# A change to a kernel

A Trainium2 kernel in raw Bass. Each change is traced through the code before it is run; then its result is given, and at the end why.

## The inputs

From the reference program:

~~~python
kernel_name = 'mk_gnn_resnorm_d4_gnn_r64_39b743'
~~~

The reference program's inputs, by name, type and shape:

~~~text
x: float32 [50000, 128]
src: int32 [25000]
dst: int32 [25000]
edge_weight: float32 [25000]
edge_weight1: float32 [25000, 1]
L0_gnn_W_edge: float32 [257, 128]
L0_gnn_b_edge: float32 [128]
L0_gnn_W_node: float32 [256, 128]
L0_gnn_b_node: float32 [128]
L1_gnn_q_w0: float32 [128, 128]
L1_gnn_q_b0: float32 [128]
L1_gnn_k_w0: float32 [128, 128]
L1_gnn_k_b0: float32 [128]
L1_gnn_v_w0: float32 [128, 128]
L1_gnn_v_b0: float32 [128]
L1_gnn_s_w0: float32 [128, 128]
L1_gnn_s_b0: float32 [128]
L1_gnn_q_w1: float32 [128, 128]
L1_gnn_q_b1: float32 [128]
L1_gnn_k_w1: float32 [128, 128]
L1_gnn_k_b1: float32 [128]
L1_gnn_v_w1: float32 [128, 128]
L1_gnn_v_b1: float32 [128]
L1_gnn_s_w1: float32 [128, 128]
L1_gnn_s_b1: float32 [128]
L2_gnn_W_l: float32 [128, 128]
L2_gnn_b_l: float32 [128]
L2_gnn_W_r: float32 [128, 128]
L2_gnn_b_r: float32 [128]
L2_gnn_W_e: float32 [1, 128]
L2_gnn_att: float32 [4, 32]
L2_gnn_bias: float32 [128]
L2_gnn_ln_w: float32 [128]
L2_gnn_ln_b: float32 [128]
L3_gnn_W: float32 [128, 128]
~~~

## The kernel

This version passes the check below. Parts that the changes do not touch are left out, as marked.

~~~python
from contextlib import ExitStack
import concourse.bass as bass
from concourse import mybir
from concourse.alu_op_type import AluOpType as ALU
F32 = mybir.dt.float32
BF16 = mybir.dt.bfloat16
I32 = mybir.dt.int32
U8 = mybir.dt.uint8
ACT = mybir.ActivationFunctionType
AX_X = mybir.AxisListType.X
P = 128
NODES, EDGES = 50000, 25000
# ... lines 13 to 27 left out
        self.slot = c % 2
        self.half = i + (c - c % 2) // 2
# ... lines 30 to 48 left out
def wait(eng, sem, value):
    if not (isinstance(value, int) and value <= 0):
        eng.wait_ge(sem, value)
def quarters(ap):
    return [ap[:, P * j:P * (j + 1)] for j in range(TILE // P)]
# ... lines 54 to 70 left out
def setup(nc, io, h):
    with ExitStack() as ctx:
        ctx.enter_context(nc.cleanup_on_exit())
        sem = lambda name: nc.alloc_semaphore(name)
# ... lines 75 to 207 left out
def norm_scale(nc, act, h, g, a, b, var, lnv, rstd, var_ready, lnv_ready, rstd_ready, out_ready):
    act.wait_ge(var_ready, g.n + 1)
    wait(act, rstd_ready, g.n)
    nc.scalar.activation(lnv[:, 4 * a:4 * b], var[:, g.slot, 4 * a:4 * b], ACT.Ln, bias=h.eps[:, :],
                         scale=1.0 / P).then_inc(lnv_ready, 1)
    act.wait_ge(lnv_ready, g.n + 1)
    wait(act, out_ready, g.n - 1)
    nc.scalar.activation(rstd[:, g.slot, 4 * a:4 * b], lnv[:, 4 * a:4 * b], ACT.Exp,
                         scale=-0.5).then_inc(rstd_ready, 1)
def norm_apply(nc, dve, t, g, a, b, cen, rstd, xo, rstd_ready, out_ready, node_stored, edge_stored):
    dve.wait_ge(rstd_ready, g.n + 1)
    free_of_stores(dve, t, g, a, b, node_stored, edge_stored)
    scale = rstd[:, g.slot, 4 * a:4 * b].rearrange("p (b o) -> p b o", o=1).to_broadcast([P, 4 * (b - a), P])
    nc.vector.tensor_tensor(by_row(xo[:, g.slot, a:b, :].rearrange("p b n -> p (b n)")),
                            by_row(cen[:, g.slot, a:b, :].rearrange("p b n -> p (b n)")),
                            scale, ALU.mult).then_inc(out_ready, 1)
def free_of_stores(eng, t, g, a, b, node_stored, edge_stored):
    if a == 0:
        wait(eng, node_stored[g.slot], 16 * g.half)
    if b == 3:
        e = Tile(g.i, g.c - 1)
        wait(eng, edge_stored[e.slot], 16 * e.half)
def store_group(sp, g, a, b, t, table, xo, out_ready, node_stored, edge_stored):
    if not g:
        return
    sp.wait_ge(out_ready, g.n + 1)
    if a == 0:
        sp.dma_start(node_rows(table, g.n), xo[:, g.slot, 0:2, :]).then_inc(node_stored[g.slot], 16)
    if b == 3:
        e = Tile(g.i, g.c - 1)
        sp.dma_start(edge_rows(table, e.n), by_row(xo[:, g.slot, 2, :])).then_inc(edge_stored[e.slot], 16)
def all_stored(sp, node_stored, edge_stored):
    for s in range(2):
        sp.wait_ge(node_stored[s], 16 * STEPS // 2)
        sp.wait_ge(edge_stored[s], 16 * STEPS // 2)
def layer0(nc, io, h):
    with ExitStack() as ctx:
        ctx.enter_context(nc.cleanup_on_exit())
        sem = lambda name: nc.alloc_semaphore("e_" + name)
        sb = lambda name, shape, dt=F32: ctx.enter_context(nc.sbuf_tensor(name, shape, dt))
        bank = lambda name: ctx.enter_context(nc.psum_tensor(name, [P, TILE], F32))
# ... lines 249 to 253 left out
        xn, xnT = sb("xn", [P, 2, 2, TILE]), sb("xnT", [P, 2, 2, TILE])
# ... lines 255 to 258 left out
        var, lnv, rstd = sb("var", [P, 2, 12]), sb("lnv", [P, 12]), sb("rstd", [P, 2, 12])
# ... lines 260 to 263 left out
        psE = [bank(f"psE{k}") for k in range(2)]
        src_landed, dst_landed, node_landed, erow_landed, found_landed, node_stored, edge_stored = [
            [sem(f"{n}{s}") for s in range(2)] for n in
            ("src_landed", "dst_landed", "node_landed", "erow_landed", "found_landed", "node_stored", "edge_stored")]
        (starts, ix_ready, found_kept, turned, turned_sb, erow_zero, z_ready, z01_ready, msg_ready, red_ready,
         yn_ready, ye_ready, yn01_ready, ye01_ready, lrn_ready, lre_ready, tn_ready, te_ready,
         en_ready, ee_ready, cn_ready, ce_ready, sq_ready, var_ready, lnv_ready, rstd_ready, out_ready) = map(sem, (
# ... lines 271 to 276 left out
        def _(pool):
            def step(t):
                now, last = t.tile(0), t.tile(1)
                if now:
                    s = now.slot
                    wait(pool, found_landed[s], 128 * now.half)
                    wait(pool, src_landed[s], 64 * now.half)
                    wait(pool, dst_landed[s], 64 * now.half)
# ... lines 285 to 298 left out
                if last:
                    pool.wait_ge(found_landed[last.slot], 128 * (last.half + 1))
# ... lines 301 to 305 left out
        def _(sp):
            sp.wait_ge(erow_zero, 1)
            def step(t):
                now, (g, a, b) = t.tile(0), t.group(2)
                if now:
                    s = now.slot
                    wait(sp, turned, 4 * now.n - 4)
                    sp.dma_start(xn[:, s, :, :], node_rows(x0, now.n)).then_inc(node_landed[s], 16)
# ... lines 314 to 319 left out
        def _(pe):
            def turn(k, now, rows, landed, count):
                pe.wait_ge(landed, count)
                wait(pe, turned_sb, 4 * now.n + k - 1)
                for o, x in zip(quarters(psT[k % 2]), quarters(rows)):
                    ins = nc.tensor.transpose(o, x, h.w["ident"][:, :])
                ins.then_inc(turned, 1)
            def centred(dst, src):
                for o, x in zip(quarters(dst), quarters(src)):
                    ins = nc.tensor.matmul(o, x, h.w["center"][:, :], start=True, stop=True)
                return ins
            def step(t):
                now, last = t.tile(0), t.tile(1)
                if now:
# ... lines 334 to 337 left out
                    turn(3, now, xn[:, s, 1, :], node_landed[s], 16 * (now.half + 1))
# ... lines 339 to 344 left out
                if now:
                    pe.wait_ge(turned_sb, 4 * now.n + 2)
                    pe.wait_ge(erow_landed[s], 16 * (now.half + 1))
# ... lines 348 to 352 left out
                    for b in range(2):
                        pe.wait_ge(turned_sb, 4 * now.n + 3 + b)
# ... lines 355 to 358 left out
                        nc.tensor.matmul(psY[b][:, :], h.w["w_node"][:, :], xnT[:, s, b, :],
                                         start=True, stop=True).then_inc(yn_ready, 1)
                if last:
                    pe.wait_ge(te_ready, last.n + 1)
                    wait(pe, cn_ready, 2 * last.n + 1)
                    centred(psE[0], tT[:, 2, :]).then_inc(ee_ready, 1)
                if now:
                    for b in range(2):
# ... lines 367 to 371 left out
                        centred(psE[b], tT[:, b, :]).then_inc(en_ready, 1)
            run_steps(pe, 1, step)
        @block.scalar
        def _(act):
            nc.scalar.preload_act_table_set(LN_EXP)
            def step(t):
                now, last, (g, a, b) = t.tile(0), t.tile(1), t.group(1)
                if now:
                    s = now.slot
                    for k, dst in enumerate((xsT[:, s, :], xdT[:, s, :], xnT[:, s, 0, :], xnT[:, s, 1, :])):
# ... lines 382 to 388 left out
                        nc.scalar.activation(dst, psT[k % 2][:, :], ACT.Copy).then_inc(turned_sb, 1)
                if last:
                    act.wait_ge(ye_ready, last.n + 1)
                    wait(act, lre_ready, last.n)
                    nc.scalar.activation(y01[:, 2, :], psY[0][:, :], ACT.Identity, bias=h.x01b_node[:, :],
                                         scale=0.01).then_inc(ye01_ready, 1)
                if g:
                    norm_scale(nc, act, h, g, a, b, var, lnv, rstd, var_ready, lnv_ready, rstd_ready, out_ready)
                if now:
                    act.wait_ge(z_ready, now.n + 1)
                    wait(act, msg_ready, now.n)
                    nc.scalar.activation(z01[:, :], psZ[:, :], ACT.Identity, bias=h.x01b_edge[:, :],
                                         scale=0.01).then_inc(z01_ready, 1)
                    for k in range(2):
                        act.wait_ge(yn_ready, 2 * now.n + 1 + k)
                        wait(act, lrn_ready, 2 * now.n - 1 + k)
                        nc.scalar.activation(y01[:, k, :], psY[k][:, :], ACT.Identity, bias=h.x01b_node[:, :],
                                             scale=0.01).then_inc(yn01_ready, 1)
                g, a, b = t.group(0)
                if g:
                    wait(act, out_ready, g.n - 1)
                if last:
                    act.wait_ge(ee_ready, last.n + 1)
                    nc.scalar.activation(cen[:, g.slot, 2, :], psE[0][:, :], ACT.Copy).then_inc(ce_ready, 1)
                if now:
                    for k in range(2):
                        act.wait_ge(en_ready, 2 * now.n + 1 + k)
                        nc.scalar.activation(cen[:, g.slot, k, :], psE[k][:, :], ACT.Copy).then_inc(cn_ready, 1)
                if g:
# ... lines 418 to 421 left out
                    wait(act, var_ready, g.n)
# ... lines 423 to 425 left out
        def _(dve):
            nc.vector.memset(erow[:, :, :], 0.0).then_inc(erow_zero, 1)
            def step(t):
                now, last, (g, a, b) = t.tile(0), t.tile(1), t.group(1)
                if g:
                    norm_sum(nc, dve, g, a, b, sq, var, sq_ready, var_ready, rstd_ready)
# ... lines 432 to 442 left out
                if last:
                    dve.wait_ge(lre_ready, last.n + 1)
                    wait(dve, ee_ready, last.n)
                    nc.vector.tensor_tensor(tT[:, 2, :], lr[:, 2, :], xdT[:, last.slot, :],
                                            ALU.add).then_inc(te_ready, 1)
                if now:
# ... lines 449 to 452 left out
                    nc.vector.tensor_tensor_scan(red[:, s, :], h.cont[:, bass.ds(now.n * TILE, TILE)], msg[:, :],
                                                 first, ALU.mult, ALU.add).then_inc(red_ready, 1)
# ... lines 455 to 459 left out
                    for k in range(2):
                        dve.wait_ge(lrn_ready, 2 * now.n + 1 + k)
                        wait(dve, en_ready, 2 * now.n - 1 + k)
                        nc.vector.tensor_tensor(tT[:, k, :], lr[:, k, :], xnT[:, s, k, :], ALU.add).then_inc(tn_ready, 1)
                if g:
                    norm_apply(nc, dve, t, g, a, b, cen, rstd, xo, rstd_ready, out_ready, node_stored, edge_stored)
            run_steps(dve, 2, step)
def gather_pair(nc, pool, h, now, table, ix, ix_ready, starts, xs, xd, src_landed, dst_landed, turned, per_step):
    s = now.slot
    wait(pool, src_landed[s], 64 * now.half)
    wait(pool, dst_landed[s], 64 * now.half)
# ... lines 471 to 474 left out
    for k, (rows, landed) in enumerate(((xs, src_landed), (xd, dst_landed))):
        for j in range(4):
            at = bass.IndirectOffsetOnAxis(ap=ix[:, s, 4 * k + j:4 * k + j + 1], axis=0)
            pool.indirect_dma_start(out=quarters(rows[:, s, :])[j], out_offset=None, in_=table,
                                    in_offset=at).then_inc(landed[s], 16)
def conv(nc, io, h, layer):
    with ExitStack() as ctx:
        ctx.enter_context(nc.cleanup_on_exit())
        tag = f"c{layer}_"
        sem = lambda name: nc.alloc_semaphore(tag + name)
        sb = lambda name, shape, dt=F32: ctx.enter_context(nc.sbuf_tensor(tag + name, shape, dt))
        bank = lambda name: ctx.enter_context(nc.psum_tensor(tag + name, [P, TILE], F32))
        table, result = (io["x1"], io["h1"]) if layer == 0 else (io["h1"], io["x2"])
        w_q, w_k, w_v = (h.w[f"{k}{layer}"] for k in "qkv")
        w_s = h.w["s0"] if layer == 0 else h.s1c
        to_rows = h.w["ident"] if layer == 0 else h.w["center"]
        s_bias = h.s_b0 if layer == 0 else h.s_b1c
        b_q, b_k, b_v = h.col(f"q_b{layer}"), h.col(f"k_b{layer}"), h.b_vs[:, layer:layer + 1]
# ... lines 493 to 495 left out
        xn, xnT = sb("xn", [P, 2, 2, TILE]), sb("xnT", [P, 2, 2, TILE])
        q, kq = sb("q", [P, TILE]), sb("kq", [P, TILE])
        m = sb("m", [P, 2, TILE + 1])
        drop, dropm, c, u, p = (sb(n, [P, TILE]) for n in ("drop", "dropm", "c", "u", "p"))
        pv, den, num = sb("pv", [P, TILE]), sb("den", [P, 2, TILE]), sb("num", [P, 2, TILE])
        lnd, rden, agg = (sb(n, [P, TILE]) for n in ("lnd", "rden", "agg"))
        pre, xo = sb("pre", [P, 2, 3, TILE]), sb("xo", [P, 2, 3, TILE])
        xe = None if layer else sb("xe", [P, 2, TILE])
        x1r = sb("x1r", [P, 2, 3, TILE]) if layer else None
        sq = sb("sq", [P, 3, TILE]) if layer else None
        var, lnv, rstd = sb("var", [P, 2, 12]), sb("lnv", [P, 12]), sb("rstd", [P, 2, 12])
        psT = [bank(f"psT{k}") for k in range(2)]
        psQ, psV, psA = bank("psQ"), bank("psV"), bank("psA")
        psE = [bank(f"psE{k}") for k in range(3)]
        src_landed, dst_landed, node_landed, x1n_landed, x1e_landed, node_stored, edge_stored = [
            [sem(f"{n}{s}") for s in range(2)] for n in
            ("src_landed", "dst_landed", "node_landed", "x1n_landed", "x1e_landed", "node_stored", "edge_stored")]
        (starts, starts_sp, ix_ready, turned, turned_sb, q_ready, q_sb, k_ready, v_ready, kq_ready, a_ready, carry_ready, m_ready,
         drop_ready, dropm_ready, c_ready, u_ready, p_ready, pv_ready, den_ready, num_ready, lnd_ready, rden_ready,
         agg_ready, en_ready, ee_ready, oute_ready, pren_ready, pree_ready, sq_ready, var_ready, lnv_ready, rstd_ready,
         out_ready) = map(sem, (
             "starts", "starts_sp", "ix_ready", "turned", "turned_sb", "q_ready", "q_sb", "k_ready", "v_ready", "kq_ready", "a_ready",
             "carry_ready", "m_ready", "drop_ready", "dropm_ready", "c_ready", "u_ready", "p_ready", "pv_ready",
             "den_ready", "num_ready", "lnd_ready", "rden_ready", "agg_ready", "en_ready", "ee_ready", "oute_ready",
             "pren_ready", "pree_ready", "sq_ready", "var_ready", "lnv_ready", "rstd_ready", "out_ready"))
# ... lines 521 to 528 left out
        def _(sp):
            def step(t):
                now, last, (g, a, b) = t.tile(0), t.tile(1), t.group(2)
                if now:
                    s = now.slot
                    wait(sp, turned, 4 * now.n - 4)
                    sp.dma_start(xn[:, s, :, :], node_rows(table, now.n)).then_inc(node_landed[s], 16)
                if layer:
                    u0 = t.group(0)[0]
                    if u0:
                        wait(sp, pren_ready, 2 * u0.n - 2)
# ... lines 540 to 542 left out
                    if now:
                        sp.dma_start(x1r[:, u0.slot, 0:2, :], node_rows(io["x1"], now.n)).then_inc(x1n_landed[now.slot], 16)
                    if last:
                        sp.dma_start(by_row(x1r[:, u0.slot, 2, :]),
                                     edge_rows(io["x1"], last.n)).then_inc(x1e_landed[last.slot], 16)
                if layer:
                    store_group(sp, g, a, b, t, result, xo, out_ready, node_stored, edge_stored)
                    return
                if last:
                    sp.wait_ge(out_ready, last.n + 1)
                    sp.dma_start(node_rows(result, last.n), xo[:, last.slot, 0:2, :]).then_inc(node_stored[last.slot], 16)
                old = t.tile(3)
                if old:
                    sp.wait_ge(oute_ready, old.n + 1)
                    sp.dma_start(edge_rows(result, old.n), by_row(xe[:, old.slot, :])).then_inc(edge_stored[old.slot], 16)
            run_steps(sp, 3, step)
            all_stored(sp, node_stored, edge_stored)
        @block.tensor
        def _(pe):
            def turn(k, now, rows, landed, count):
                pe.wait_ge(landed, count)
                wait(pe, turned_sb, 4 * now.n + k - 1)
# ... lines 565 to 597 stand in the diff
                    for o, x, y in zip(quarters(psE[2]), quarters(agg), quarters(xdT[:, last.slot, :])):
                        nc.tensor.matmul(o, x, to_rows[:, :], start=True, stop=False)
                        ins = nc.tensor.matmul(o, y, w_s[:, :], start=False, stop=True)
                    ins.then_inc(ee_ready, 1)
            run_steps(pe, 1, step)
        @block.scalar
        def _(act):
            nc.scalar.preload_act_table_set(LN_EXP)
            def step(t):
                now, last, old, (g, a, b) = t.tile(0), t.tile(1), t.tile(2), t.group(1)
                if now:
                    s = now.slot
                    for k, dst in enumerate((xsT[:, s, :], xdT[:, s, :])):
                        act.wait_ge(turned, 4 * now.n + k + 1)
                        if k == 0:
                            wait(act, v_ready, now.n - 1)
                        else:
                            wait(act, ee_ready, now.n - 1)
                        nc.scalar.activation(dst, psT[k][:, :], ACT.Copy).then_inc(turned_sb, 1)
                if layer and g:
                    if a == 0:
                        act.wait_ge(pren_ready, 2 * g.n + 2)
                    if b == 3:
# ... lines 621 to 630 stand in the diff
                    nc.scalar.activation(c[:, :], dropm[:, :], ACT.Exp).then_inc(c_ready, 1)
                    act.wait_ge(u_ready, last.n + 1)
# ... lines 633 to 648 stand in the diff
                    nc.scalar.activation(lnd[:, :], den[:, last.slot, :], ACT.Ln).then_inc(lnd_ready, 1)
                    act.wait_ge(lnd_ready, last.n + 1)
                    wait(act, agg_ready, last.n)
                    nc.scalar.activation(rden[:, :], lnd[:, :], ACT.Exp, scale=-1.0).then_inc(rden_ready, 1)
                if now and not layer:
                    act.wait_ge(pren_ready, 2 * now.n + 2)
                    wait(act, node_stored[s], 16 * now.half)
                    nc.scalar.activation(xo[:, s, 0:2, :], pre[:, s, 0:2, :], ACT.Relu).then_inc(out_ready, 1)
            run_steps(act, 2, step)
        @block.vector
        def _(dve):
            nc.vector.memset(m[:, 0, 0:1], 0.0).then_inc(carry_ready, 1)
            def step(t):
                now, last, (g, a, b) = t.tile(0), t.tile(1), t.group(1)
                if last:
                    s = last.slot
                    dve.wait_ge(a_ready, last.n + 1)
                    dve.wait_ge(carry_ready, last.n + 1)
                    here = bass.ds(last.n * TILE, TILE)
                    nc.vector.tensor_tensor_scan(m[:, s, 1:TILE + 1], h.far[:, here], psA[:, :], m[:, s, 0:1],
                                                 ALU.add, ALU.max).then_inc(m_ready, 1)
                    dve.wait_ge(m_ready, last.n + 1)
# ... lines 671 to 678 left out
                                                   op0=ALU.min, op1=ALU.add).then_inc(dropm_ready, 1)
                    wait(dve, drop_ready, last.n)
                    nc.vector.tensor_copy(m[:, 1 - s, 0:1], m[:, s, TILE:TILE + 1]).then_inc(carry_ready, 1)
                if layer and g:
                    norm_sum(nc, dve, g, a, b, sq, var, sq_ready, var_ready, rstd_ready)
                if last:
                    dve.wait_ge(p_ready, last.n + 1)
                    wait(dve, num_ready, last.n)
                    nc.vector.scalar_tensor_tensor(out=pv[:, :], in0=psV[:, :], scalar=b_v, in1=p[:, :],
                                                   op0=ALU.add, op1=ALU.mult).then_inc(pv_ready, 1)
                    first = isinstance(last.n, int) and last.n == 0
                    dve.wait_ge(c_ready, last.n + 1)
                    wait(dve, lnd_ready, last.n - 1)
                    wait(dve, den_ready, last.n)
                    nc.vector.tensor_tensor_scan(den[:, s, :], c[:, :], p[:, :],
                                                 0.0 if first else den[:, 1 - s, TILE - 1:TILE],
                                                 ALU.mult, ALU.add).then_inc(den_ready, 1)
                    dve.wait_ge(pv_ready, last.n + 1)
                    wait(dve, agg_ready, last.n - 1)
                    wait(dve, num_ready, last.n)
                    nc.vector.tensor_tensor_scan(num[:, s, :], c[:, :], pv[:, :],
                                                 0.0 if first else num[:, 1 - s, TILE - 1:TILE],
# ... lines 701 to 706 stand in the diff
                        dve.wait_ge(en_ready, 2 * now.n + 1 + k)
# ... lines 708 to 724 stand in the diff
                    for k in range(a, b):
                        if k < 2:
                            dve.wait_ge(en_ready, 2 * now.n + 1 + k)
                            dve.wait_ge(x1n_landed[now.slot], 16 * (now.half + 1))
                        else:
                            dve.wait_ge(ee_ready, last.n + 1)
                            dve.wait_ge(x1e_landed[last.slot], 16 * (last.half + 1))
                        nc.vector.tensor_tensor(pre[:, g.slot, k, :], psE[k][:, :], x1r[:, g.slot, k, :],
                                                ALU.add).then_inc(pren_ready if k < 2 else pree_ready, 1)
            run_steps(dve, 2 if layer else 1, step)
def layer2(nc, io, h):
    with ExitStack() as ctx:
        ctx.enter_context(nc.cleanup_on_exit())
        sem = lambda name: nc.alloc_semaphore("g_" + name)
        sb = lambda name, shape, dt=F32: ctx.enter_context(nc.sbuf_tensor("g_" + name, shape, dt))
        bank = lambda name: ctx.enter_context(nc.psum_tensor("g_" + name, [P, TILE], F32))
        table = io["x2"]
        ix = sb("ix", [P, 2, 8], I32)
        xs, xd = sb("xs", [P, 2, TILE]), sb("xd", [P, 2, TILE])
        xsT, xdT = sb("xsT", [P, 2, TILE]), sb("xdT", [P, 2, TILE])
        xn, xnT = sb("xn", [P, 2, 2, TILE]), sb("xnT", [P, 2, 2, TILE])
        erow = sb("erow", [P, 2, TILE])
# ... lines 747 to 751 left out
        den, num = sb("den", [P, 2, TILE]), sb("num", [P, 2, TILE])
        rden, agg = sb("rden", [P, TILE]), sb("agg", [P, TILE])
# ... lines 754 to 757 left out
        var, lnv, rstd = ([sb(f"{n}{k}", [P, 12]) for k in range(3)] for n in ("var", "lnv", "rstd"))
        psT = [bank(f"psT{k}") for k in range(2)]
        psZ, psY, psV, psS, psA, psE = (bank(n) for n in ("psZ", "psY", "psV", "psS", "psA", "psE"))
        psF, psG = (psE, psT[1], psT[0]), (psT[1], psT[0], psE)
        (src_landed, dst_landed, node_landed, erow_landed, far_landed, x2n_landed, x2e_landed, node_stored,
         edge_stored, out_stored) = [[sem(f"{n}{s}") for s in range(2)] for n in (
             "src_landed", "dst_landed", "node_landed", "erow_landed", "far_landed", "x2n_landed", "x2e_landed",
             "node_stored", "edge_stored", "out_stored")]
        (starts, starts_sp, ix_ready, turned, turned_sb, erow_zero, z_ready, zs_ready, z02_ready, zs02_ready, zl_ready, zsl_ready,
         y_ready, v_ready, s_ready, a_ready, as_ready, lself_ready, top_ready, carry_ready, m_ready, drop_ready,
         dropm_ready, u_ready, us_ready, c_ready, p_ready, ps_ready, both_ready, pv_ready, pvs_ready, ptot_ready,
         den_ready, num_ready, lnd_ready, rden_ready, agg_ready, gn_ready, ge_ready, en_ready, ee_ready, pre1n_ready,
         pre1e_ready, n1_ready, n1n_turned, n1e_turned, affn_ready, affe_ready, fn_ready, fe_ready, pre2n_ready,
         pre2e_ready, x3_ready, x4_ready) = map(sem, (
             "starts", "starts_sp", "ix_ready", "turned", "turned_sb", "erow_zero", "z_ready", "zs_ready", "z02_ready",
             "zs02_ready", "zl_ready", "zsl_ready", "y_ready", "v_ready", "s_ready", "a_ready", "as_ready",
             "lself_ready", "top_ready", "carry_ready", "m_ready", "drop_ready", "dropm_ready", "u_ready", "us_ready",
             "c_ready", "p_ready", "ps_ready", "both_ready", "pv_ready", "pvs_ready", "ptot_ready", "den_ready",
             "num_ready", "lnd_ready", "rden_ready", "agg_ready", "gn_ready", "ge_ready", "en_ready", "ee_ready",
             "pre1n_ready", "pre1e_ready", "n1_ready", "n1n_turned", "n1e_turned", "affn_ready", "affe_ready",
             "fn_ready", "fe_ready", "pre2n_ready", "pre2e_ready", "x3_ready", "x4_ready"))
        sq_ready, var_ready, lnv_ready, rstd_ready = ([sem(f"{n}{k}") for k in range(3)] for n in (
            "sq_ready", "var_ready", "lnv_ready", "rstd_ready"))
        block = ctx.enter_context(nc.Block())
        @block.gpsimd
        def _(pool):
            def step(t):
                now, old, (g, a, _) = t.tile(0), t.tile(2), t.group(4)
# ... lines 786 to 788 left out
                if old:
                    pool.wait_ge(m_ready, old.n + 1)
                    pool.wait_ge(lself_ready, old.n + 1)
                    wait(pool, ps_ready, old.n)
                    nc.gpsimd.tensor_tensor(us[:, :], lself[:, :], m[:, old.slot, 1:TILE + 1],
                                            ALU.subtract).then_inc(us_ready, 1)
                    pool.wait_ge(ps_ready, old.n + 1)
                    pool.wait_ge(p_ready, old.n + 1)
                    wait(pool, den_ready, old.n)
                    nc.gpsimd.tensor_tensor(both[:, :], p[:, :], ps[:, :], ALU.add).then_inc(both_ready, 1)
                if g and a == 0:
                    pool.wait_ge(rstd_ready[2], g.n + 1)
                    pool.wait_ge(x3_ready, g.n + 1)
                    wait(pool, out_stored[g.slot], 16 * g.half)
                    nc.gpsimd.tensor_tensor(by_row(x4o[:, g.slot, :, :].rearrange("p b n -> p (b n)")),
                                            by_row(x3o[:, g.slot, 0:2, :].rearrange("p b n -> p (b n)")),
                                            rstd[2][:, 0:8].rearrange("p (b o) -> p b o", o=1).to_broadcast([P, 8, P]),
                                            ALU.mult).then_inc(x4_ready, 1)
            run_steps(pool, 4, step)
        @block.sync
        def _(sp):
            sp.wait_ge(erow_zero, 1)
            def step(t):
                now, last, (g0, _, _), (g2, a2, b2), (g3, a3, b3) = (
                    t.tile(0), t.tile(1), t.group(0), t.group(3), t.group(4))
                if now:
                    s = now.slot
                    wait(sp, turned, 4 * now.n - 4)
                    sp.dma_start(xn[:, s, :, :], node_rows(table, now.n)).then_inc(node_landed[s], 16)
# ... lines 818 to 834 left out
                store_group(sp, g2, a2, b2, t, io["x3"], x3o, x3_ready, node_stored, edge_stored)
# ... lines 836 to 839 left out
            all_stored(sp, node_stored, edge_stored)
# ... lines 841 to 843 left out
        def _(pe):
            def turned_rows(dst, src):
                for o, x in zip(quarters(dst), quarters(src)):
                    ins = nc.tensor.transpose(o, x, h.w["ident"][:, :])
                return ins
            def centred(dst, src):
                for o, x in zip(quarters(dst), quarters(src)):
                    ins = nc.tensor.matmul(o, x, h.w["center"][:, :], start=True, stop=True)
                return ins
            def step(t):
                now, last, (g, a, b) = t.tile(0), t.tile(1), t.group(1)
                before, _, before_b = t.group(2)
                if now:
                    s = now.slot
                    for k, (rows, landed) in enumerate(((xs, src_landed), (xd, dst_landed))):
                        pe.wait_ge(landed[s], 64 * (now.half + 1))
                        wait(pe, pre1n_ready, 2 * now.n - k)
                        turned_rows(psT[k], rows[:, s, :]).then_inc(turned, 1)
                    pe.wait_ge(turned_sb, 4 * now.n + 2)
                    pe.wait_ge(erow_landed[s], 16 * (now.half + 1))
# ... lines 864 to 870 left out
                    pe.wait_ge(node_landed[s], 16 * (now.half + 1))
                    for k in range(2):
                        turned_rows(psT[k], xn[:, s, k, :]).then_inc(turned, 1)
# ... lines 874 to 876 left out
                    for k, (ps_, read) in enumerate(((psZ, zl_ready), (psY, zsl_ready))):
                        pe.wait_ge(turned_sb, 4 * now.n + 3 + k)
                        pe.wait_ge(read, now.n + 1)
                        nc.tensor.matmul(ps_[:, :], h.w["w_l"][:, :], xnT[:, s, k, :],
                                         start=True, stop=True).then_inc(y_ready, 1)
                    pe.wait_ge(lself_ready, now.n + 1)
                    nc.tensor.matmul(psA[:, :], h.att_m[:, :], zl[:, :], start=True, stop=True).then_inc(a_ready, 1)
# ... lines 884 to 887 left out
                if g:
                    pe.wait_ge(n1_ready, g.n + 1)
                    for k in range(a, b):
# ... lines 891 to 894 left out
                        else:
                            if now:
                                pe.wait_ge(turned_sb, 4 * now.n + 3 + k)
# ... lines 898 to 907 left out
                if now:
                    for k in range(2):
# ... lines 910 to 914 left out
                        centred(psG[k], gT[:, k, :]).then_inc(en_ready, 1)
                if last:
                    pe.wait_ge(ge_ready, last.n + 1)
                    pe.wait_ge(pre2n_ready, 2 * g.n + 1)
                    centred(psG[2], gT[:, 2, :]).then_inc(ee_ready, 1)
            run_steps(pe, 2, step)
        @block.scalar
        def _(act):
            nc.scalar.preload_act_table_set(LN_EXP)
            def step(t):
                now, last = t.tile(0), t.tile(1)
                (g1, a1, b1), (g2, a2, b2), (g3, a3, b3) = (t.group(k) for k in (1, 2, 3))
                if now:
                    s = now.slot
                    for k, dst in enumerate((xsT[:, s, :], xdT[:, s, :])):
                        act.wait_ge(turned, 4 * now.n + k + 1)
                        wait(act, v_ready if k == 0 else s_ready, now.n - 1)
                        nc.scalar.activation(dst, psT[k][:, :], ACT.Copy).then_inc(turned_sb, 1)
                if g1:
# ... lines 934 to 937 left out
                    wait(act, var_ready[0], g1.n)
                    nc.scalar.activation(sq1[:, a1:b1, :], pre1[:, a1:b1, :], ACT.Square).then_inc(sq_ready[0], 1)
                if now:
                    for ps_, ready, count_ready, bias, dst, read in (
# ... lines 942 to 945 left out
                        nc.scalar.activation(dst[:, :], ps_[:, :], ACT.Identity, bias=bias[:, :],
                                             scale=0.2).then_inc(count_ready, 1)
                nc.scalar.preload_act_table_set(LN_EXP)
                if last:
                    act.wait_ge(dropm_ready, last.n + 1)
                    wait(act, num_ready, last.n)
# ... lines 952 to 959 left out
                if now:
                    for k in range(2):
                        act.wait_ge(turned, 4 * now.n + k + 3)
                        wait(act, y_ready, 2 * now.n - 3 + k)
                        nc.scalar.activation(xnT[:, s, k, :], psT[k][:, :], ACT.Copy).then_inc(turned_sb, 1)
                for k, g, a, b, used, eps in ((0, g1, a1, b1, n1_ready, h.eps), (1, g2, a2, b2, x3_ready, h.eps),
                                              (2, g3, a3, min(b3, 2), x4_ready, h.eps4)):
                    if g and a < b:
                        act.wait_ge(var_ready[k], g.n + 1)
                        wait(act, rstd_ready[k], g.n)
                        nc.scalar.activation(lnv[k][:, 4 * a:4 * b], var[k][:, 4 * a:4 * b], ACT.Ln,
                                             bias=eps[:, :], scale=1.0 / P).then_inc(lnv_ready[k], 1)
                        act.wait_ge(lnv_ready[k], g.n + 1)
                        wait(act, used, g.n)
                        nc.scalar.activation(rstd[k][:, 4 * a:4 * b], lnv[k][:, 4 * a:4 * b], ACT.Exp,
                                             scale=-0.5).then_inc(rstd_ready[k], 1)
                if last:
                    act.wait_ge(den_ready, last.n + 1)
                    wait(act, agg_ready, last.n)
                    nc.scalar.activation(rden[:, :], den[:, last.slot, :], ACT.Ln,
                                         bias=h.den_eps[:, :]).then_inc(lnd_ready, 1)
                    act.wait_ge(lnd_ready, last.n + 1)
                    nc.scalar.activation(rden[:, :], rden[:, :], ACT.Exp, scale=-1.0).then_inc(rden_ready, 1)
# ... lines 983 to 992 left out
                if now:
                    for k, ps_ in enumerate((psZ, psY)):
                        act.wait_ge(y_ready, 2 * now.n + 1 + k)
                        wait(act, en_ready, 2 * now.n - 1 + k)
                        nc.scalar.activation(gT[:, k, :], ps_[:, :], ACT.Gelu, bias=h.bl_out[:, :],
                                             scale=1.0 / (1.0 + DEN_EPS)).then_inc(gn_ready, 1)
                if last:
                    act.wait_ge(agg_ready, last.n + 1)
                    wait(act, ee_ready, last.n)
                    nc.scalar.activation(gT[:, 2, :], agg[:, :], ACT.Gelu, bias=h.col("g_bias")).then_inc(ge_ready, 1)
                if g2 and a2 == 0:
                    act.wait_ge(x3_ready, g2.n + 1)
                    wait(act, var_ready[2], g2.n)
                    nc.scalar.activation(sq3[:, :, :], x3o[:, g2.slot, 0:2, :], ACT.Square).then_inc(sq_ready[2], 1)
                if g1:
# ... lines 1008 to 1011 left out
                    wait(act, var_ready[1], g1.n)
# ... lines 1013 to 1015 left out
        def _(dve):
            def sums(k, g, a, b, sq):
                if g and a < b:
                    dve.wait_ge(sq_ready[k], g.n + 1)
                    wait(dve, rstd_ready[k], g.n)
                    nc.vector.tensor_reduce(var[k][:, 4 * a:4 * b], by_row(sq[:, a:b, :].rearrange(
                        "p b n -> p (b n)")), AX_X, ALU.add).then_inc(var_ready[k], 1)
            nc.vector.memset(erow[:, :, :], 0.0).then_inc(erow_zero, 1)
            nc.vector.memset(m[:, 0, 0:1], 0.0).then_inc(carry_ready, 1)
            def scaled(k, g, dst, src, a, b, ready):
                dve.wait_ge(rstd_ready[k], g.n + 1)
                scale = rstd[k][:, 4 * a:4 * b].rearrange("p (b o) -> p b o", o=1).to_broadcast([P, 4 * (b - a), P])
                nc.vector.tensor_tensor(by_row(dst.rearrange("p b n -> p (b n)")),
                                        by_row(src.rearrange("p b n -> p (b n)")), scale, ALU.mult).then_inc(ready, 1)
            def step(t):
                now, last = t.tile(0), t.tile(1)
                (g0, a0, b0), (g1, a1, b1), (g2, a2, b2), (g3, a3, b3) = (t.group(k) for k in range(4))
                if last:
                    s = last.slot
                    dve.wait_ge(a_ready, last.n + 1)
# ... lines 1036 to 1064 left out
                if now:
                    dve.wait_ge(as_ready, now.n + 1)
                    dve.wait_ge(far_landed[now.slot], 16 * (now.half + 1))
# ... lines 1068 to 1071 left out
                if last:
                    dve.wait_ge(p_ready, last.n + 1)
                    wait(dve, ptot_ready, last.n)
                    nc.vector.scalar_tensor_tensor(out=pv[:, :], in0=psV[:, :], scalar=h.col("b_l"), in1=p[:, :],
                                                   op0=ALU.add, op1=ALU.mult).then_inc(pv_ready, 1)
# ... lines 1077 to 1128 left out
def layer3(nc, io, h):
    with ExitStack() as ctx:
        ctx.enter_context(nc.cleanup_on_exit())
        sem = lambda name: nc.alloc_semaphore("f_" + name)
        sb = lambda name, shape, dt=F32: ctx.enter_context(nc.sbuf_tensor("f_" + name, shape, dt))
        bank = lambda name: ctx.enter_context(nc.psum_tensor("f_" + name, [P, TILE], F32))
# ... lines 1135 to 1140 left out
        var, lnv, rstd = sb("var", [P, 4]), sb("lnv", [P, 4]), sb("rstd", [P, 4])
        xo = sb("xo", [P, 2, TILE])
        psT = [bank(f"psT{k}") for k in range(2)]
        psY, psE = bank("psY"), bank("psE")
# ... lines 1145 to 1152 left out
        def _(pool):
            def step(t):
                now, old = t.tile(0), t.tile(2)
# ... lines 1156 to 1187 left out
        def _(pe):
            def step(t):
                now, last = t.tile(0), t.tile(1)
                if now:
# ... lines 1192 to 1194 left out
                    for o, x in zip(quarters(psT[s]), quarters(xs[:, s, :])):
                        ins = nc.tensor.transpose(o, x, h.w["ident"][:, :])
# ... lines 1197 to 1202 left out
                    for o, x in zip(quarters(psE), quarters(reluT)):
                        ins = nc.tensor.matmul(o, x, h.w["center"][:, :], start=True, stop=True)
# ... lines 1205 to 1269 left out
        h.avg = square("avg")
# ... lines 1271 to 1343 left out
~~~

## The check

Each version is built for the chip and then run in the instruction-level simulator with its race detector on. The run must end, and the outputs must be finite and agree with the reference within bounds. A version can fail by a data race, a semaphore race, a deadlock, NaN or inf, wrong values, a read of memory that it has not written, or a refusal by the build. The simulator fills memory that was never written with NaN and refuses most reads of bytes that still belong to an earlier tile.

## Change 1, to the kernel above

~~~diff
--- before.py
+++ after.py
@@ -565,33 +565,34 @@
                 for o, x in zip(quarters(psT[k % 2]), quarters(rows)):
                     ins = nc.tensor.transpose(o, x, h.w["ident"][:, :])
                 ins.then_inc(turned, 1)
+            def own_rows(now, k):
+                pe.wait_ge(turned_sb, 4 * now.n + 3 + k)
+                wait(pe, pren_ready, 2 * now.n - 1 + k)
+                for o, x in zip(quarters(psE[k]), quarters(xnT[:, now.slot, k, :])):
+                    ins = nc.tensor.matmul(o, x, w_s[:, :], start=True, stop=not layer)
+                    if layer:
+                        ins = nc.tensor.matmul(o, h.avg[:, :], s_bias[:, :], start=False, stop=True)
+                ins.then_inc(en_ready, 1)
             def step(t):
                 now, last = t.tile(0), t.tile(1)
                 if now:
                     s = now.slot
                     turn(0, now, xs[:, s, :], src_landed[s], 64 * (now.half + 1))
                     turn(1, now, xd[:, s, :], dst_landed[s], 64 * (now.half + 1))
-                    turn(2, now, xn[:, s, 0, :], node_landed[s], 16 * (now.half + 1))
-                    turn(3, now, xn[:, s, 1, :], node_landed[s], 16 * (now.half + 1))
                     pe.wait_ge(turned_sb, 4 * now.n + 2)
                     wait(pe, kq_ready, now.n)
                     nc.tensor.matmul(psQ[:, :], w_q[:, :], xdT[:, s, :], start=True, stop=True).then_inc(q_ready, 1)
-                    for k in range(2):
-                        pe.wait_ge(turned_sb, 4 * now.n + 3 + k)
-                        wait(pe, pren_ready, 2 * now.n - 1 + k)
-                        for o, x in zip(quarters(psE[k]), quarters(xnT[:, s, k, :])):
-                            ins = nc.tensor.matmul(o, x, w_s[:, :], start=True, stop=not layer)
-                            if layer:
-                                ins = nc.tensor.matmul(o, h.avg[:, :], s_bias[:, :], start=False, stop=True)
-                        ins.then_inc(en_ready, 1)
+                    turn(2, now, xn[:, s, 0, :], node_landed[s], 16 * (now.half + 1))
+                    turn(3, now, xn[:, s, 1, :], node_landed[s], 16 * (now.half + 1))
                     pe.wait_ge(q_sb, now.n + 1)
                     nc.tensor.matmul(psQ[:, :], w_k[:, :], xsT[:, s, :], start=True, stop=True).then_inc(k_ready, 1)
                     wait(pe, pv_ready, now.n)
                     nc.tensor.matmul(psV[:, :], w_v[:, :], xsT[:, s, :], start=True, stop=True).then_inc(v_ready, 1)
-                if now:
+                    own_rows(now, 0)
                     pe.wait_ge(kq_ready, now.n + 1)
                     wait(pe, u_ready, now.n)
                     nc.tensor.matmul(psA[:, :], h.w["heads8"][:, :], kq[:, :], start=True, stop=True).then_inc(a_ready, 1)
+                    own_rows(now, 1)
                 if last:
                     pe.wait_ge(agg_ready, last.n + 1)
                     wait(pe, pree_ready if layer else oute_ready, last.n)
@@ -621,10 +622,6 @@
                         act.wait_ge(pree_ready, g.n)
                     wait(act, var_ready, g.n)
                     nc.scalar.activation(sq[:, a:b, :], pre[:, g.slot, a:b, :], ACT.Square).then_inc(sq_ready, 1)
-                if old and not layer:
-                    act.wait_ge(ee_ready, old.n + 1)
-                    wait(act, edge_stored[old.slot], 16 * old.half)
-                    nc.scalar.activation(xe[:, old.slot, :], psE[2][:, :], ACT.Relu).then_inc(oute_ready, 1)
                 if last:
                     act.wait_ge(dropm_ready, last.n + 1)
                     wait(act, num_ready, last.n)
@@ -633,16 +630,20 @@
                     wait(act, pv_ready, last.n)
                     wait(act, den_ready, last.n)
                     nc.scalar.activation(p[:, :], u[:, :], ACT.Exp).then_inc(p_ready, 1)
-                if layer and g:
-                    norm_scale(nc, act, h, g, a, b, var, lnv, rstd, var_ready, lnv_ready, rstd_ready, out_ready)
-                if now:
+                if old and not layer:
+                    act.wait_ge(ee_ready, old.n + 1)
+                    wait(act, edge_stored[old.slot], 16 * old.half)
+                    nc.scalar.activation(xe[:, old.slot, :], psE[2][:, :], ACT.Relu).then_inc(oute_ready, 1)
+                if now:
+                    act.wait_ge(q_ready, now.n + 1)
+                    wait(act, kq_ready, now.n)
+                    nc.scalar.activation(q[:, :], psQ[:, :], ACT.Identity, bias=b_q).then_inc(q_sb, 1)
                     for k in range(2):
                         act.wait_ge(turned, 4 * now.n + k + 3)
                         wait(act, en_ready, 2 * now.n - 3 + k)
                         nc.scalar.activation(xnT[:, s, k, :], psT[k][:, :], ACT.Copy).then_inc(turned_sb, 1)
-                    act.wait_ge(q_ready, now.n + 1)
-                    wait(act, kq_ready, now.n)
-                    nc.scalar.activation(q[:, :], psQ[:, :], ACT.Identity, bias=b_q).then_inc(q_sb, 1)
+                if layer and g:
+                    norm_scale(nc, act, h, g, a, b, var, lnv, rstd, var_ready, lnv_ready, rstd_ready, out_ready)
                 if last:
                     act.wait_ge(den_ready, last.n + 1)
                     wait(act, rden_ready, last.n)
@@ -701,6 +702,17 @@
                                                  ALU.mult, ALU.add).then_inc(num_ready, 1)
                 if layer and g:
                     norm_apply(nc, dve, t, g, a, b, pre, rstd, xo, rstd_ready, out_ready, node_stored, edge_stored)
+                if now:
+                    dve.wait_ge(k_ready, now.n + 1)
+                    dve.wait_ge(q_sb, now.n + 1)
+                    wait(dve, a_ready, now.n)
+                    nc.vector.scalar_tensor_tensor(out=kq[:, :], in0=psQ[:, :], scalar=b_k, in1=q[:, :],
+                                                   op0=ALU.add, op1=ALU.mult).then_inc(kq_ready, 1)
+                if last:
+                    dve.wait_ge(rden_ready, last.n + 1)
+                    dve.wait_ge(num_ready, last.n + 1)
+                    wait(dve, ee_ready, last.n)
+                    nc.vector.tensor_tensor(agg[:, :], num[:, last.slot, :], rden[:, :], ALU.mult).then_inc(agg_ready, 1)
                 if now and not layer:
                     wait(dve, out_ready, now.n - 1)
                     for k in range(2):
@@ -708,17 +720,6 @@
                         nc.vector.tensor_tensor(by_row(pre[:, now.slot, k, :]), by_row(psE[k][:, :]),
                                                 s_bias[:, :].rearrange("p (o f) -> p o f", o=1).to_broadcast([P, 4, P]),
                                                 ALU.add).then_inc(pren_ready, 1)
-                if now:
-                    dve.wait_ge(k_ready, now.n + 1)
-                    dve.wait_ge(q_sb, now.n + 1)
-                    wait(dve, a_ready, now.n)
-                    nc.vector.scalar_tensor_tensor(out=kq[:, :], in0=psQ[:, :], scalar=b_k, in1=q[:, :],
-                                                   op0=ALU.add, op1=ALU.mult).then_inc(kq_ready, 1)
-                if last:
-                    dve.wait_ge(rden_ready, last.n + 1)
-                    dve.wait_ge(num_ready, last.n + 1)
-                    wait(dve, ee_ready, last.n)
-                    nc.vector.tensor_tensor(agg[:, :], num[:, last.slot, :], rden[:, :], ALU.mult).then_inc(agg_ready, 1)
                 g, a, b = t.group(0)
                 if g and layer:
                     wait(dve, out_ready, g.n - 1)
~~~

### Trace

1. The hunks, in order.
 - PE in `conv`: adds `own_rows(now, k)`, which writes `psE[k]` from `xnT` and increments `en_ready`. `turn(2)` and `turn(3)` (`psT[0]`, `psT[1]`, `turned`) move after the `w_q` matmul. Own rows 0 goes after the `w_v` matmul and own rows 1 after the `psA` matmul.
 - ACT, first part: the layer 0 `xe` Relu (`psE[2]`, `oute_ready`) leaves its place ahead of the `last` block.
 - ACT, second part: that Relu lands after the `p` Exp. The `q` activation moves ahead of the two `xnT` copies, and `norm_scale` moves after them.
 - DVE: `kq` and `agg` move ahead of the layer 0 `pre` adds. They still follow `norm_apply`.

2. `psT` banks. Does a later turn overwrite a bank that ACT still reads? The wait is `wait(pe, turned_sb, 4 * now.n + k - 1)`. ACT still increments `turned_sb` in the order xs, xd, xn0, xn1.
 - Tile 0: `turn(2)` needs 1 (the xs copy out of `psT[0]`) and `turn(3)` needs 2.
 - Tile 1: `turn(0)` needs 3 (the xn0 copy of tile 0) and `turn(1)` needs 4.
 - Tile 7: 27, 28, 29, 30, the same pattern.
 
 The `turned` increments also keep their order, so the ACT waits `4n+1` to `4n+4` name the same turns. SP's `4n-4` still means that all of tile n-2 is turned.

3. `psQ`. The writer of q waits `kq_ready >= n`, so DVE has read tile n-1's key. The `w_k` matmul waits `q_sb >= n+1`, after ACT's read. DVE waits for both `k_ready` and `q_sb`. With only `turn(2)` and `turn(3)` in between, no wait is lost. The SBUF tile `q` is rewritten behind `wait(act, kq_ready, now.n)`.

4. Can PE and ACT block each other around the moved turns? At tile n, ACT copies xs and xd, and PE then issues the q matmul and turns 2 and 3. Those turns need only `node_landed` and `turned_sb` 4n+1 and 4n+2. ACT reaches `q_ready` after `c`, `p` and the `xe` Relu, then copies xn0 and xn1 on `turned` 4n+3 and 4n+4. PE's next wait is `q_sb >= n+1`, and both turns precede it. Up to these copies ACT therefore needs nothing that PE issues after that wait.

5. `xnT` and `psE[0..1]`. Own rows k waits `turned_sb` 4n+3+k, exactly its copy. The copy into slot s waits `en_ready` 2n-3+k, the rows of tile n-2: tile 2 needs 1 and 2, tile 7 needs 11 and 12. `en_ready` still rises k=0, then k=1. The bank wait `pren_ready` 2n-1+k is tile n-1's DVE read: 1 and 2 at tile 1, 13 and 14 at tile 7. At tile 0 the values are -1 and 0, which `wait` skips.
 
 Own rows 0 and 1 are now separated by a matmul into `psA`, another bank. In each `psE` bank the start/stop pair for a quarter finishes before the next quarter's start. The Trainium skill's PSUM page says a `first_mm` clears bits and not data, so finished quarters stay intact.

6. `psA` and `psV`. Does the DVE read of `psV` still follow its write? DVE waits `a_ready >= last.n+1` at its step start, and the `w_v` matmul precedes the `psA` matmul on PE. The Trainium skill's TensorE page states that matmuls complete in program order. The overwrite of `psV` waits `pv_ready >= n`, and that of `psA` waits `u_ready >= n`. The producer of `u` is in omitted lines, which the diff does not touch.

7. The moved `xe` Relu, layer 0. At step n, ACT waits `ee_ready >= n-1`, which PE raises at the end of step n-1. PE's own wait there is `oute_ready >= n-2`, raised by ACT in step n-1 after `p`. That `p` depends on DVE work started by `a_ready` n-1 from PE step n-2. At step n=5: ACT needs `ee_ready` 4 from PE step 4, which needs `oute_ready` 3 from ACT step 4, which needs `ee_ready` 3 from PE step 3. The chain descends, so no cycle closes. `psE[2]` is still rewritten only after the Relu, and `xe` still waits `edge_stored`.

8. `norm_scale` after `q` and `xnT`, layer 1. DVE's `norm_apply` waits `rstd_ready >= g.n+1` and stands before `kq`. Could ACT then wait on something behind `kq`? Ahead of `norm_scale` ACT now needs `q_ready` n+1 (PE needs only `kq_ready` n), `turned` up to 4n+4 (step 4), and `en_ready` up to 2n-2, all from tile n-2. None requires `kq_ready` n+1. `norm_scale` itself needs `var_ready`, which DVE raises before `pv`, and the old `out_ready` g.n-1. DVE then goes on to `kq`. The `Square` stays earlier than `norm_scale`, with its own waits. `lnv` still waits `rstd_ready`, and `rstd` still waits `out_ready`.

9. DVE order in layer 0: `pv`, `den`, `num`, `kq`, `agg`, `pre`. `kq` needs `k_ready` n+1, which PE reaches once ACT has given `q_sb`. `agg` needs `rden_ready` n from ACT. ACT gives it after `xnT` and after `den_ready`, and neither depends on this step's `pre`. It also needs `ee_ready` n-1 from PE step n-1.
 
 The doubtful wait is PE's `pren_ready` 2n for own rows 1 in step n, since `pre` is now behind `agg`. That value belongs to `pre` of tile n-1 in DVE step n-1. It follows `agg` of tile n-2, which needs only `ee_ready` n-2 and ACT's `rden` of step n-1. `pre` of tile n-1 needs `en_ready` 2n, from own rows 1 in PE step n-1, which precedes the edge block there. So the order descends again.

10. End of a step. ACT's final Relu waits `pren_ready` 2n+2, hence own rows 1 of tile n. Those need `kq_ready` n+1 (before `agg` on DVE) and `turned_sb` 4n+4 (already given). PE's edge block needs `agg_ready` n, which precedes `pre` on DVE. In layer 1 the `pre` adds remain after `agg`, and k=2 waits `ee_ready`, raised by PE after both own-row groups. All of it drains.

11. Buffers with moved accesses. `kq` is rewritten after `a_ready >= n`, the `psA` matmul of tile n-1. `agg` is rewritten after `ee_ready >= last.n`. `rden` is rewritten after `agg_ready >= last.n`. `num` has its own completion wait before `agg`; the Trainium skill says that the Vector DRAIN does not make a same-engine read after write safe. `pre` slot reuse keeps `out_ready` n-1. Every moved wait travels with its instruction.

12. Edges and names. In the last steps `now` is empty; all `own_rows` calls lie under `if now`, and the `last` and `old` blocks do not use them. `now.slot` equals the previous `s`. On ACT, `s` is still set under the first `if now`. On DVE the moved blocks use no stale `s`. Operands, engines and bank count are unchanged, so no new legality question arises.

13. Weighing. No count moved against its producer, and every cross-engine wait refers to an earlier step or an earlier point of the same step. The riskiest new access is `turn(2)` into `psT[0]` and its later xn0 copy, now placed around the q path. It is closed by `wait(pe, turned_sb, 4 * now.n + k - 1)` and `act.wait_ge(turned, 4 * now.n + k + 3)`. The nearest risk of a hang is `norm_scale` behind `q`, closed because `q_ready` needs only `kq_ready` n. The forecast is a pass.

Verdict before the run: it passes the check (chance of passing: 94 in 100).

### Result

The version passed the check.

## Why change 1 passed

A near version deadlocked:

~~~text
DeadlockException: Deadlock detected!
simulate(): machine quiescent with 31 timeline(s) still parked — deadlock:
  core 0 I-2465: parked on SemWait { wait: SyncWait { sync_type: semaphore, id: 117, ant_name: Some("c0_turned"), wait_mode: sem_ge_imm, wait_value: Some(6), wait_reg: None }, receive_overhead_ns: 8 }
  core 0 I-2668: parked on SemWait { wait: SyncWait { sync_type: semaphore, id: 147, ant_name: Some("c0_out_ready"), wait_mode: sem_ge_imm, wait_value: Some(1), wait_reg: None }, receive_overhead_ns: 0 }
[cut]
~~~

From that version to this one:

~~~diff
--- before.py
+++ after.py
@@ -703,4 +703,15 @@
                 if layer and g:
                     norm_apply(nc, dve, t, g, a, b, pre, rstd, xo, rstd_ready, out_ready, node_stored, edge_stored)
+                if now:
+                    dve.wait_ge(k_ready, now.n + 1)
+                    dve.wait_ge(q_sb, now.n + 1)
+                    wait(dve, a_ready, now.n)
+                    nc.vector.scalar_tensor_tensor(out=kq[:, :], in0=psQ[:, :], scalar=b_k, in1=q[:, :],
+                                                   op0=ALU.add, op1=ALU.mult).then_inc(kq_ready, 1)
+                if last:
+                    dve.wait_ge(rden_ready, last.n + 1)
+                    dve.wait_ge(num_ready, last.n + 1)
+                    wait(dve, ee_ready, last.n)
+                    nc.vector.tensor_tensor(agg[:, :], num[:, last.slot, :], rden[:, :], ALU.mult).then_inc(agg_ready, 1)
                 if now and not layer:
                     wait(dve, out_ready, now.n - 1)
@@ -710,15 +721,4 @@
                                                 s_bias[:, :].rearrange("p (o f) -> p o f", o=1).to_broadcast([P, 4, P]),
                                                 ALU.add).then_inc(pren_ready, 1)
-                if now:
-                    dve.wait_ge(k_ready, now.n + 1)
-                    dve.wait_ge(q_sb, now.n + 1)
-                    wait(dve, a_ready, now.n)
-                    nc.vector.scalar_tensor_tensor(out=kq[:, :], in0=psQ[:, :], scalar=b_k, in1=q[:, :],
-                                                   op0=ALU.add, op1=ALU.mult).then_inc(kq_ready, 1)
-                if last:
-                    dve.wait_ge(rden_ready, last.n + 1)
-                    dve.wait_ge(num_ready, last.n + 1)
-                    wait(dve, ee_ready, last.n)
-                    nc.vector.tensor_tensor(agg[:, :], num[:, last.slot, :], rden[:, :], ALU.mult).then_inc(agg_ready, 1)
                 g, a, b = t.group(0)
                 if g and layer:
~~~

The dangerous place in layer 0 is the second group of own rows. On PE, `own_rows(now, 1)` now stands after `pe.wait_ge(kq_ready, now.n + 1)`. The DVE `pre` add for k=1 waits `en_ready` at `2 * now.n + 1 + k`. DVE must therefore issue the `kq` instruction, with `.then_inc(kq_ready, 1)`, before that add. This version does.

The near version put both `pre` adds first. At tile 0, DVE waits for `en_ready` 2, PE stops at `kq_ready` 1 before own rows 1, and `kq` stands behind DVE's wait: a cycle.

The message does not name this pair, but its two waits fit. `c0_out_ready` at 1 is likely SP's first result store; that value comes from ACT's Relu, which needs `pren_ready` 2. Of the turns, PE has issued only tile 0's four when it stops, so `c0_turned` cannot reach 6. Its waiter is likely Pool's gather, whose wait is left out.

The starting kernel also had `pre` before `kq`. There PE issued both own-row groups before waiting for `kq_ready` at `now.n + 1`, which protected it.

The deciding rule comes from the code: each queue passes its waits in order, so a wait may not stand before the instruction that its producer needs.

On a chip. No chip run of this version is shown, and a pass in the simulator leaves that open.

The trace in hindsight. The forecast was right. Steps 9 and 10 decide it: the DVE order "`kq`, `agg`, `pre`", with own rows 1 needing `kq_ready` n+1.
- Step 8, "PE needs only `kq_ready` n", and step 13, "`q_ready` needs only `kq_ready` n": PE also waits `turned_sb` 4n+2 and the turns' landings. The closure survives.
- Step 9, `agg` of tile n-2 "needs only `ee_ready` n-2 and ACT's `rden`": it also waits `num_ready` n-1, raised earlier on DVE.

Step 13 ranks `turn(2)` and `norm_scale` as the nearest risks; the near run points to `pre` against `kq`. Step 6 leaves the producer of `u` to omitted lines. The pass settles the doubts over hangs in steps 4 and 7 to 10, in the simulator only.

To carry over. When a producer on one queue is moved behind a wait for another engine, check that the other engine issues the instruction raising that semaphore before its own wait for the moved producer.
